# A change to a kernel

A Trainium2 kernel in raw Bass. Each change is traced through the code before it is run; then its result is given, and at the end why.

## The inputs

From the reference program:

~~~python
kernel_name = 'mk_adaln_d1_jaxref_r4_392f64'
~~~

The reference program's inputs, by name, type and shape:

~~~text
L0_attn_x: float32 [8, 512, 256]
L0_attn_gamma_h: float32 [256]
L0_attn_wq_h: float32 [256, 512]
L0_attn_wkv_h: float32 [256, 1024]
L0_attn_wo_h: float32 [512, 256]
L0_attn_ln_g: float32 [256]
L0_attn_ln_b: float32 [256]
L0_attn_wqkv_l: float32 [256, 1536]
L0_attn_wo_l: float32 [512, 256]
L0_attn_rt_q: float32 [256]
L0_attn_rt_kv: float32 [256]
L0_ffn_W_fc: float32 [1024, 256]
L0_ffn_W_proj: float32 [256, 1024]
L0_c: float32 [8, 256]
L0_wmod: float32 [256, 1536]
~~~

## The kernel

This version passes the check below. Parts that the changes do not touch are left out, as marked.

~~~python
from contextlib import ExitStack
import concourse.bass as bass
from concourse import mybir
F32 = mybir.dt.float32
F32R = mybir.dt.float32r
BF16 = mybir.dt.bfloat16
I32 = mybir.dt.int32
ALU = mybir.AluOpType
ACT = mybir.ActivationFunctionType
AX = mybir.AxisListType
P = 128
B, N, D = 8, 512, 256
H, DH = 8, 64
INNER = H * DH
W = 64
SEL = 256
F = 4 * D
STEPS = 5
T = N // P
KD = D // P
# ... lines 21 to 27 stand in the diff
SLOTS = LIGHT + HEAVY
# ... lines 29 to 37 stand in the diff
    6: [("Q", 3), ("K", 3)],
    7: [("HV", 1), ("Z3", 0), ("Z3", 1)],
    8: [("SR", 0), ("FC", 0), ("FC", 1)],
    9: [("FC", 2), ("YA", 0)],
    10: [("RK", 0), ("FC", 3), ("YA", 1), ("SR", 1)],
# ... lines 43 to 47 left out
    16: [("YA", 7), ("ZT", 1)],
    17: [("HQ", 1), ("HK", 1)],
    18: [("LO", 0), ("NQ", 0)],
    19: [("LO", 1), ("NK", 0)],
    20: [("LO", 2), ("NV", 0)],
    21: [("LO", 3), ("NV", 1)],
# ... lines 54 to 72 stand in the diff
    "tail": [u for u in iteration_units(False, True) if u[0] in MLP_UNITS],
}
BANKED = {s: [u for u in units if u[0] != "YA"] for s, units in SEGMENTS.items()}
USES = {s: [len(u[k::BANKS]) for k in range(BANKS)] for s, u in BANKED.items()}
def bank_use(segment, b, unit):
    i = BANKED[segment].index(unit)
    bank, before = i % BANKS, i // BANKS
# ... lines 80 to 91 left out
def adaln_block_kernel(nc, x, gamma_h, wq_h, wkv_h, wo_h, ln_g, ln_b, wqkv_l, wo_l, rt_q, rt_kv,
                       w_fc, w_proj, c, wmod, out):
    with ExitStack() as ctx:
        def sb(name, shape, dt=F32):
            return ctx.enter_context(nc.sbuf_tensor(name, shape, dt))
        def sem(name):
            return ctx.enter_context(nc.semaphore(name))
        mod_rows = nc.dram_tensor("mod_rows", [B, 4 * D], F32, kind="Internal").ap()
        sorted_rows = [nc.dram_tensor(f"sorted_rows{r}", [N, D], F32, kind="Internal").ap() for r in range(2)]
        routed_out = nc.dram_tensor("routed_out", [N, D], F32, kind="Internal").ap()
        ident = sb("ident", [P, P])
# ... lines 103 to 111 left out
        wqkv = [sb(f"wqkv{i}", [P, KD, 3 * INNER], F32R) for i in range(2)]
        wq_r = [sb(f"wq_r{i}", [P, KD, INNER], F32R) for i in range(2)]
        wkv_r = [sb(f"wkv_r{i}", [P, KD, 2 * INNER], F32R) for i in range(2)]
        wfcT = [sb(f"wfcT{i}", [P, KD, F], F32R) for i in range(2)]
        wprojT = [sb(f"wprojT{i}", [P, FT, D], F32R) for i in range(2)]
        wo_light = sb("wo_light", [P, PAIRS, D])
        wo_heavy = sb("wo_heavy", [P, PAIRS, D])
        xa = sb("xa", [P, T, D])
        h1 = sb("h1", [P, T, D])
# ... lines 121 to 127 left out
        marks = sb("marks", [P, 4])
# ... lines 129 to 132 left out
        mod_a = full[:, 0, :].rearrange("p (a d) -> p a d", a=2)
        late = sb("late", [P, 1792])
# ... lines 135 to 137 left out
        qbd = sb("qbd", [P, 2, NW, P])
        kT = sb("kT", [P, 2, N])
        v = sb("v", [P, T, INNER])
        v_r = sb("v_r", [P, SEL // P, INNER])
        probs = sb("probs", [P, 2, 512])
        probsT = sb("probsT", [P, 512])
# ... lines 144 to 146 left out
        loT = sb("loT", [P, PAIRS, N])
# ... lines 148 to 162 left out
        hid = sb("hid", [P, 3, N])
        hid_parts = [sb(f"hid_parts{i}", [P, 2, N], F32R) for i in range(2)]
        hid_relu = hid[:, 0:2, :]
        lg = hid[:, 0, :].rearrange("p (a d) -> p a d", a=2)
        hid_square = hid[:, 2, :]
        spikes = sb("spikes", [P, 2, 2 * D])
        membrane = sb("membrane", [P, 2, 2 * D])
        drive, neg_mem = membrane[:, 0, :], membrane[:, 1, :]
        raw_wmod = [loT[:, 0:3, :].rearrange("p t n -> p (t n)"), late[:, 0:1536]]
# ... lines 172 to 185 stand in the diff
        ps_y = [ctx.enter_context(nc.psum_tensor(f"ps_y{i}", [P, 512], F32)) for i in range(2)]
        ps_unit = [ctx.enter_context(nc.psum_tensor(f"ps_unit{i}", [P, 512], F32)) for i in range(BANKS)]
# ... lines 188 to 190 left out
        zeros_made = sem("zeros_made")
        zero_rows_stored = sem("zero_rows_stored")
        x_loaded = sem("x_loaded")
        mod_a_loaded = sem("mod_a_loaded")
        small_loaded = sem("small_loaded")
        c_loaded = sem("c_loaded")
        wmod_loaded = sem("wmod_loaded")
        wqkv_loaded = sem("wqkv_loaded")
        wr_loaded = sem("wr_loaded")
        wmlp_loaded = sem("wmlp_loaded")
        wo_loaded = sem("wo_loaded")
        exp_c = sem("exp_c")
        setup_chain = sem("setup_chain")
        silu_ready = sem("silu_ready")
        mod_stored = sem("mod_stored")
        mod_ready = sem("mod_ready")
        high_made = sem("high_made")
        low_made = sem("low_made")
# ... lines 209 to 263 left out
        def wait_drained(eng, segment, b, *units):
            last = {}
            for u in sorted(units, key=BANKED[segment].index):
                bank, before = bank_use(segment, b, u)
# ... lines 268 to 303 stand in the diff
                    mod_rows[bass.ds(n, 1), first * D:last * D]
                return row.rearrange("a n -> (a n)").partition_broadcast(P)
            def batch(t, n):
                a = t[n:n + 1] if isinstance(n, int) else t[bass.ds(n, 1)]
                return a.rearrange("a (t p) d -> p (a t) d", p=P)
            def load_sorted(segment, n):
                sp.wait_ge(scattered, 128 * n + 128)
                seal_waits(sp)
                if segment != "start":
                    wait_drained(sp, segment, n - 1, ("HT", 1))
# ... lines 314 to 320 left out
            def store_ho(segment, b):
                for t in range(2):
                    wait_drained(sp, segment, b, ("HO", t))
# ... lines 324 to 326 left out
            def iteration(segment, b, first=False, last=False):
                if not last:
                    sp.wait_ge(xT_high, 2 * b + 2)
                    sp.dma_start(xa[:, :, :], batch(x, b + 1)).then_inc(x_loaded, 16)
                    sp.wait_ge(xT_low, 2 * b + 2)
                    sp.dma_start(mod_a[:, :, :].rearrange("p a d -> p (a d)"),
                                 mod_row(b + 1, 0, 2)).then_inc(mod_a_loaded, 16)
                if not first:
                    sp.wait_ge(final_ready, 2 * b - 1)
                    sp.dma_start(gate_b[:, :], mod_row(b - 1, 3, 4)).then_inc(gate_b_loaded, 16)
                    store_ho(segment, b)
# ... lines 338 to 352 stand in the diff
            iteration("last", B - 1, last=True)
            sp.wait_ge(final_ready, 2 * B - 1)
            sp.dma_start(gate_b[:, :], mod_row(B - 1, 3, 4)).then_inc(gate_b_loaded, 16)
# ... lines 356 to 360 left out
        def _(pool):
            pool.memset(ident[:, :], 0.0).then_inc(consts_made, 1)
# ... lines 363 to 367 left out
            pool.affine_select(out=ident[:, :], in_=ident[:, :], compare_op=ALU.not_equal, fill=1.0, base=0,
                               pattern=[[-1, P]], channel_multiplier=1).then_inc(consts_made, 1)
# ... lines 370 to 375 stand in the diff
                pool.tensor_scalar(veps[:, i, :], mv[:, i, :, 1], 1e-5, 1.0, ALU.add, ALU.mult).then_inc(chain, 1)
                pool.wait_ge(chain, count)
# ... lines 378 to 382 left out
            def rstd2(n):
# ... lines 384 to 388 left out
                pool.tensor_tensor(musq[:, :], musq[:, :], mv[:, 1, :, 1], ALU.add).then_inc(pool_chain, 1)
                pool.wait_ge(pool_chain, 5 * n + 4)
                seal_waits(pool)
                pool.tensor_scalar(veps[:, 3, :], musq[:, :], float(D), 1e-24, ALU.mult, ALU.max).then_inc(pool_chain, 1)
# ... lines 393 to 401 left out
            def score_diag(segment, n, r):
                pool.wait_ge(score_ready, 2 * n + r + 1)
                if r == 1:
                    wait_drained(pool, segment, n - 1, ("SR", 0))
# ... lines 406 to 409 left out
            def scatter(segment, n, r, t):
                if t == 0:
                    wait_drained(pool, segment, n - 1, ("RK", r))
# ... lines 413 to 438 left out
            def low_part(segment, b, unit):
# ... lines 440 to 442 left out
                wait_drained(pool, segment, b, unit)
                pool.wait_ge(highs, 2 * n + k + 1)
                pool.tensor_tensor(parts[1][:, k, :], full[:, k, :], parts[0][:, k, :].bitcast(F32),
                                   ALU.subtract).then_inc(lows, 1)
            def square_low(segment, b, f):
# ... lines 448 to 455 left out
                pool.tensor_tensor(hid_parts[1][:, f % 2, :], hid_square, hid_parts[0][:, f % 2, :].bitcast(F32),
                                   ALU.subtract).then_inc(hid_low, 1)
            def add_x(segment, b, t):
                pool.wait_ge(lx_loaded, 16 * b + 16)
                wait_drained(pool, segment, b, ("LO", t))
                pool.tensor_tensor(lx[:, t, :], lx[:, t, :], lg[:, t % 2, :], ALU.add).then_inc(lx_ready, 1)
            def final(n, half):
# ... lines 463 to 468 left out
                pool.tensor_tensor(sp2, sp2, x2[:, 2 * half:2 * half + 2, :], ALU.add).then_inc(final_ready, 1)
            def unit(segment, b, u):
                kind, i = u
                if kind == "FC":
                    square_low(segment, b, i)
                elif kind in ("Z3", "ZT"):
                    low_part(segment, b, u)
                elif kind == "LO":
                    add_x(segment, b, i)
            def iteration(segment, b, first=False, last=False):
# ... lines 479 to 505 left out
                if not first:
                    final(b - 1, 1)
# ... lines 508 to 517 stand in the diff
            with pool.Fori(1, B - 1) as b:
                iteration("loop", b)
# ... lines 520 to 527 left out
        def _(act):
# ... lines 529 to 533 left out
            act.wait_ge(wqkv_loaded, 32)
            for k in range(KD):
                act.activation(wqkv[0][:, k, :], raw_wqkv[k], ACT.Copy).then_inc(high_made, 1)
            def drain(segment, b, unit):
                bank, before = bank_use(segment, b, unit)
                act.wait_ge(filled[bank], before + 1)
                return ps_unit[bank], drained[bank]
            def query(segment, b, unit):
                kind, i = unit
                ps, free = drain(segment, b, unit)
                if segment == "start":
                    act.wait_ge(zeros_made, 2)
# ... lines 546 to 554 left out
                ins.then_inc(free, 1)
            def unit(segment, b, u):
# ... lines 557 to 559 left out
                elif kind in ("K", "NK"):
                    ps, free = drain(segment, b, u)
                    act.activation(kT[:, i % 2, :], ps[:, :], ACT.Copy).then_inc(free, 1)
                elif kind == "HK":
                    ps, free = drain(segment, b, u)
                    act.activation(kT_r[:, 2 * i:2 * i + 2, :], ps[:, :].rearrange("p (a n) -> p a n", a=2),
                                   ACT.Copy).then_inc(free, 1)
                elif kind == "ZT":
                    ps, free = drain(segment, b, u)
# ... lines 569 to 573 left out
                    act.activation(full[:, i, :], ps[:, :], ACT.Identity, bias=ln_cols[:, 1, i:i + 1],
                                   scale=ln_cols[:, 0, i:i + 1]).then_inc(free, 1)
                elif kind == "Z3":
                    ps, free = drain(segment, b, u)
# ... lines 578 to 581 left out
                    if segment == "tail":
                        act.wait_ge(h2_low, 2 * b - 2)
# ... lines 584 to 589 stand in the diff
                        act.wait_ge(compared, 2 * b + 2 + i)
                    act.activation(score_row, ps[:, :], ACT.Copy).then_inc(free, 1)
                elif kind == "HT":
                    ps, _ = drain(segment, b, u)
                    for k in range(KD):
# ... lines 595 to 597 left out
                elif kind == "FC":
                    ps, free = drain(segment, b, u)
# ... lines 600 to 603 left out
                    act.activation(hid_relu[:, i % 2, :], ps[:, :], ACT.Relu).then_inc(free, 1)
# ... lines 605 to 608 left out
            def negate_y(b):
                act.wait_ge(hid_used, FT * b)
# ... lines 611 to 616 stand in the diff
                    act.wait_ge(zero_rows_stored, 16)
                ps = ps_scores[s % 2]
                for half, (lo, hi) in enumerate(score_columns(s)):
                    ins = act.activation(probs[:, s % 2, lo:hi], ps[:, lo:hi], ACT.Exp,
# ... lines 621 to 629 left out
            def copy_pT(n, s):
                act.wait_ge(pT_ready, n + 1)
                if not (isinstance(n, int) and n == 0):
                    act.wait_ge(oT_ready, n)
                cols = 384 if s < LIGHT else 512
                act.activation(probsT[:, 0:cols], ps_pT[:, 0:cols], ACT.Copy).then_inc(pT_copied, 1)
# ... lines 636 to 641 stand in the diff
                    if not (last and s + 1 >= SLOTS):
                        exp_step(n + 1, (s + 1) % SLOTS)
                    for u in slot_units(s, first, last):
# ... lines 645 to 662 stand in the diff
            iteration("first", 0, first=True)
# ... lines 664 to 671 left out
        def _(pe):
            def fill(segment, b, unit):
                bank, before = bank_use(segment, b, unit)
                if not (isinstance(before, int) and before == 0):
                    pe.wait_ge(drained[bank], before)
                return ps_unit[bank], filled[bank]
            def split_product(ps, w, w_cols, a, a_cols):
                n = 0
                for k in range(KD):
                    for wi, ai in ((0, 0), (0, 1), (1, 0)):
                        ins = pe.matmul(ps, w(wi, k, w_cols), a(ai, k, a_cols), start=(n == 0), stop=(n == 3 * KD - 1))
                        n += 1
                return ins
            def unit(segment, b, u):
                kind, i = u
# ... lines 687 to 692 stand in the diff
                        pe.wait_ge(xT_high, 2 * b + 4)
                        pe.wait_ge(xT_low, 2 * b + 4)
                    c0 = (0 if kind in ("Q", "NQ") else INNER) + i * P
                    ins = split_product(ps[:, :], lambda p, k, cc: wqkv[p][:, k, cc], slice(c0, c0 + P),
                                        lambda p, k, cc: xT[p][:, k, cc], slice(0, N))
# ... lines 698 to 707 left out
                elif kind in ("HQ", "HK"):
                    r = 0 if kind == "HQ" else 1
                    if i == 0:
                        pe.wait_ge(hT_high, 2 * b + 1 + r)
                        if bank_use(segment, b, u)[0] != bank_use(segment, b, ("HT", r))[0]:
                            wait_drained(pe, segment, b, ("HT", r))
# ... lines 714 to 731 left out
                elif kind == "ZT":
                    pe.wait_ge(z_ready, b + 2)
                    for t in range(T):
                        ins = pe.transpose(ps[:, t * P:(t + 1) * P], xa[:, t, i * P:(i + 1) * P], ident[:, :])
                elif kind == "Z3":
# ... lines 737 to 742 stand in the diff
                elif kind == "RK":
# ... lines 744 to 755 left out
                ins.then_inc(full_bank, 1)
# ... lines 757 to 769 left out
            def scores(segment, b, n, s):
# ... lines 771 to 773 left out
                columns = score_columns(s)
                if s < LIGHT:
                    p, m = divmod(s, T)
                    if s == 0:
                        wait_drained(pe, segment, b, ("NQ", 0), ("NK", 0))
# ... lines 779 to 802 left out
            def attend(segment, b, n, s):
# ... lines 804 to 806 left out
                if s < LIGHT:
                    p, m = divmod(s, T)
                    cols = slice(p * P, (p + 1) * P)
                    if p == 0:
                        if m == 2:
                            wait_drained(pe, segment, b, ("V", 3))
# ... lines 813 to 823 left out
                else:
                    p, _ = divmod(s - LIGHT, SEL // P)
                    if s == LIGHT:
                        wait_drained(pe, segment, b, ("HV", 0), ("HV", 1))
# ... lines 828 to 845 left out
            ps, full_bank = fill("setup", 0, ("SC", 0))
            for k in range(KD):
                ins = pe.transpose(ps[:, k * B:(k + 1) * B], silu[:, 2, k * P:(k + 1) * P], ident[0:B, 0:B])
# ... lines 849 to 854 stand in the diff
                    ins = pe.matmul(ps[:, q * B:(q + 1) * B], raw_wmod[k][:, 3 * D + q * P:3 * D + (q + 1) * P],
                                    siluT[:, k, :], start=(k == 0), stop=(k == KD - 1))
            ins.then_inc(full_bank, 1)
            for i in range(3):
                ps, full_bank = fill("setup", 0, ("MR", i))
                for k in range(KD):
# ... lines 861 to 885 stand in the diff
            scores("start", -1, 1, 1)
            wait_drained(pe, "start", -1, *PROJECTED_AHEAD)
            iteration("first", 0, first=True)
# ... lines 889 to 895 left out
        def _(dve):
            def drain(segment, b, unit):
                bank, before = bank_use(segment, b, unit)
                dve.wait_ge(filled[bank], before + 1)
                return ps_unit[bank], drained[bank]
            def stats1(n):
                dve.wait_ge(x_loaded, 16 * n + 16)
                for t in range(T):
                    ins = dve.bn_stats(bn6[:, 0, t, :], xa[:, t, :])
# ... lines 905 to 907 left out
                for t in range(T):
# ... lines 909 to 915 stand in the diff
                                                   in1=mod_a[:, 0, :], op0=ALU.subtract, op1=ALU.mult)
                ins.then_inc(ln_chain, 1)
            def modulate(n):
                dve.wait_ge(ln_chain, 3 * n + 2)
                dve.wait_ge(rstd1_ready, n + 1)
                for t in range(T):
                    ins = dve.scalar_tensor_tensor(out=h1[:, t, :], in0=xa[:, t, :], scalar=rstd[:, 0, t:t + 1],
                                                   in1=mod_a[:, 1, :], op0=ALU.mult, op1=ALU.add)
                ins.then_inc(h1_ready, 1)
            def stats2(n):
                dve.wait_ge(h1_ready, n + 1)
                for t in range(T):
                    ins = dve.bn_stats(bn6[:, 1, t, :], h1[:, t, :])
                ins.then_inc(ln_chain, 1)
                dve.wait_ge(ln_chain, 3 * n + 3)
                seal_waits(dve)
                for t in range(T):
                    ins = dve.bn_aggr(mv[:, 1, t, :], bn6[:, 1, t, :])
                ins.then_inc(mv2_ready, 1)
            def router_scores(n, r):
                if isinstance(n, int) and n == 0 and r == 0:
                    dve.wait_ge(small_loaded, 80)
                if r == 1:
                    dve.wait_ge(score_ready, 2 * n + 1)
                for t in range(T):
                    ins = dve.tensor_tensor_reduce(products[:, t, :], h1[:, t, :], router[:, r, :], 1.0, 0.0,
                                                   ALU.mult, ALU.add, score[:, r, t:t + 1])
                ins.then_inc(score_ready, 1)
            def second_norm(n):
                dve.wait_ge(mv2_ready, n + 1)
                dve.wait_ge(rstd2_ready, n + 1)
                for t in range(T):
                    ins = dve.tensor_scalar(xa[:, t, :], h1[:, t, :], mv[:, 1, t, 0:1], rstd[:, 1, t:t + 1],
                                            ALU.subtract, ALU.mult)
                ins.then_inc(z_ready, 1)
            def compare(segment, n, r):
                wait_drained(dve, segment, n - 1, ("SR", r))
                if r == 1:
                    wait_drained(dve, segment, n - 1, ("RK", 0))
                dve.wait_ge(score_ready, 2 * n + r + 1)
                for j in range(T):
                    s = score[:, r, j:j + 1]
                    e = (j + 1) * P
                    dve.tensor_scalar(greater[:, j, 0:e], score_row[:, 0:e], s, None, ALU.is_gt)
                    if j < T - 1:
                        dve.tensor_scalar(greater[:, j, e:N], score_row[:, e:N], s, None, ALU.is_ge)
                    ins = dve.scalar_tensor_tensor(out=tie[:, j, :], in0=score_row[:, j * P:e], scalar=s,
                                                   in1=later[:, :], op0=ALU.is_equal, op1=ALU.mult)
                ins.then_inc(compared, 1)
            def high_part(segment, b, unit):
                kind, k = unit
                n, highs, parts = (b + 1, xT_high, xT) if kind == "ZT" else (b - 1, h2_high, h2T)
                wait_drained(dve, segment, b, unit)
                dve.tensor_copy(parts[0][:, k, :], full[:, k, :]).then_inc(highs, 1)
            def add_rows(n):
# ... lines 971 to 973 left out
                dve.tensor_tensor(x2[:, :, :], lx[:, :, :], gathered[:, :, :], ALU.add).then_inc(x2_ready, 1)
# ... lines 975 to 991 left out
            def neuron(segment, b, half, step):
# ... lines 993 to 998 left out
                if step == 1:
# ... lines 1000 to 1002 left out
                    dve.scalar_tensor_tensor(out=drive, in0=spk, scalar=0.9, in1=yh, op0=ALU.mult,
                                             op1=ALU.subtract).then_inc(lif_chain, 1)
                    after(1)
                    dve.scalar_tensor_tensor(out=neg_mem, in0=spk, scalar=-1.0, in1=drive,
                                             op0=ALU.is_lt, op1=ALU.add).then_inc(lif_chain, 1)
# ... lines 1008 to 1010 left out
                    dve.scalar_tensor_tensor(out=spk, in0=neg_mem, scalar=-1.0, in1=spk, op0=ALU.is_lt,
                                             op1=ALU.add).then_inc(lif_chain, 1)
                    return
                k = 4 + 3 * (step - 2)
                dve.scalar_tensor_tensor(out=drive, in0=neg_mem, scalar=0.9, in1=yh, op0=ALU.mult,
                                         op1=ALU.subtract).then_inc(lif_chain, 1)
                after(k + 1)
                dve.scalar_tensor_tensor(out=neg_mem, in0=neg_mem, scalar=-1.0, in1=drive,
                                         op0=ALU.is_lt, op1=ALU.add).then_inc(lif_chain, 1)
                after(k + 2)
                last_step = step == STEPS - 1
                dve.scalar_tensor_tensor(out=spk, in0=neg_mem, scalar=-1.0, in1=spk, op0=ALU.is_lt,
                                         op1=ALU.add).then_inc(y_free if last_step else lif_chain, 1)
            def minimum(n, s):
                dve.wait_ge(scores_ready, n + 1)
                ps = ps_scores[s % 2]
                columns = score_columns(s)
# ... lines 1028 to 1038 left out
            def copy_out(n, s):
# ... lines 1040 to 1046 left out
                for h in range(2):
                    rows = slice(h * DH, (h + 1) * DH)
                    ins = dve.tensor_copy(
                        dst[rows, p, m * P:(m + 1) * P].rearrange("p (w q) -> p w q", w=2),
                        ps_oT[rows, 0:2 * P].rearrange("p (w q) -> p w q", w=2)[:, :, h * W:(h + 1) * W])
# ... lines 1052 to 1058 stand in the diff
                    ps, free = drain(segment, b, u)
                    dve.wait_ge(hT_high, 2 * b + i + 1)
                    for k in range(KD):
                        ins = dve.scalar_tensor_tensor(
                            out=hT[1][:, i, k, :], in0=ps[:, k * SEL:(k + 1) * SEL], scalar=gamma_cols[:, 1, k:k + 1],
                            in1=hT[0][:, i, k, :].bitcast(F32), op0=ALU.mult, op1=ALU.subtract)
                    ins.then_inc(free, 1)
                elif kind == "RK":
                    ps, free = drain(segment, b, u)
                    if segment != "start":
                        dve.wait_ge(rank_saved, b + 1)
                    dve.tensor_copy(rank[:, i, :], ps[:, 0:T]).then_inc(free, 1)
                elif kind == "LO":
                    ps, free = drain(segment, b, u)
                    dve.wait_ge(gate_a_loaded, 16 * b + 16)
                    if i >= 2:
                        dve.wait_ge(lx_ready, T * b + i - 1)
                    dve.tensor_tensor(lg[:, i % 2, :], ps[:, 0:D], gate_a[:, :], ALU.mult).then_inc(free, 1)
                elif kind == "HO":
                    ps, free = drain(segment, b, u)
# ... lines 1079 to 1084 stand in the diff
                    if s == 5:
                        add_rows(b - 1) if early else stats3(b - 1)
                    if s == 6 and early:
                        third_norm(b - 1)
                    steps = NEURON.get(s, [])
                    for half, step in steps[:1] if early else steps[1:]:
                        neuron(segment, b, half, step)
                if not last:
# ... lines 1093 to 1102 left out
                    if s == 8 and not early:
                        second_norm(b + 1)
                    if s == 9 and early:
                        compare(segment, b + 1, 0)
                    if s == 11 and early:
                        compare(segment, b + 1, 1)
# ... lines 1109 to 1114 stand in the diff
                        copy_out(n - 2, (s - 2) % SLOTS)
                    for u in slot_units(s, first, last):
                        unit(segment, b, u)
                    stages(segment, b, s, first, last, True)
# ... lines 1119 to 1125 left out
                dve.wait_ge(setup_chain, step[0])
            dve.wait_ge(exp_c, 1)
# ... lines 1128 to 1143 stand in the diff
            ps, free = drain("setup", 0, ("MR", 1))
# ... lines 1145 to 1152 stand in the diff
            link(dve.scalar_tensor_tensor(out=mod_gate, in0=gates_sign, scalar=-1.0, in1=gates_abs,
# ... lines 1154 to 1202 stand in the diff
            iteration("first", 0, first=True)
            with dve.Fori(1, B - 1) as b:
# ... lines 1205 to 1235 left out
~~~

## The check

Each version is built for the chip and then run in the instruction-level simulator with its race detector on. The run must end, and the outputs must be finite and agree with the reference within bounds. A version can fail by a data race, a semaphore race, a deadlock, NaN or inf, wrong values, a read of memory that it has not written, or a refusal by the build. The simulator fills memory that was never written with NaN and refuses most reads of bytes that still belong to an earlier tile. The race detector takes semaphore waits and drains, with what follows from them, as order. Queue order serves between TensorE's matmuls and transposes, except in the row-tile case below; on another engine it does not order a compute instruction's write after an earlier compute instruction's read, whatever the distance. It also counts as data races, when nothing orders them, two engines on one PSUM bank and 32-partition quadrant, reads included; two matmuls from different row tiles of one tiling mode into one bank and quadrant; and two Pool instructions in which different Q7 cores both read or both write the same 16 partitions, the cores being counted from each operand's start partition. A wait on an engine's compute instruction covers its earlier compute instructions. Most reads of SBUF or PSUM bytes last written under another tensor's name are refused, padding included.

## Change 1, to the kernel above

~~~diff
--- before.py
+++ after.py
@@ -21,7 +21,9 @@
 PAIRS = H // 2
 NW = N // W
 FT = F // P
-HIGH_PARTS = KD + 2 * KD + 8
+WF_HIGH = 3 * KD
+HIGH_PARTS = WF_HIGH + 8
+LOW_PARTS = 3 * KD + 1
 LOW_PARTS = KD + 2 * KD + 1 + 1
 LIGHT = PAIRS * T
 HEAVY = PAIRS * (SEL // P)
@@ -29,9 +31,9 @@
 SCALE = DH ** -0.5
 BANKS = 2
 SLOT_UNITS = {
-    0: [("V", 3)],
-    1: [("HT", 0), ("HO", 0), ("HO", 1)],
-    2: [("HT", 1)],
+    0: [("V", 3), ("HT", 0)],
+    1: [("HT", 1), ("HO", 0)],
+    2: [("HO", 1)],
     3: [("Q", 2)],
     4: [("K", 2)],
     5: [("HV", 0)],
@@ -54,19 +56,22 @@
     22: [("NQ", 1), ("NV", 2)],
     23: [("NK", 1)],
 }
+FIRST_UNITS = {8: [("WF", 0), ("WF", 1)], 9: [("WF", 2)], 10: [("WF", 3), ("WP", 0)], 11: [("WP", 1)],
+               12: [("WP", 2)], 13: [("WP", 3)]}
+FIRST_WEIGHTS = [u for units in FIRST_UNITS.values() for u in units]
 MLP_UNITS = ("HO", "Z3", "FC", "YA")
 NEXT_UNITS = ("ZT", "SR", "RK", "NQ", "NK", "NV")
 PROJECTED_AHEAD = [("NQ", 1), ("NK", 1), ("NV", 0), ("NV", 1), ("NV", 2)]
 def slot_units(slot, first, last):
-    return [u for u in SLOT_UNITS[slot]
-            if not (first and u[0] in MLP_UNITS) and not (last and u[0] in NEXT_UNITS)]
+    units = [u for u in SLOT_UNITS[slot]
+             if not (first and u[0] in MLP_UNITS) and not (last and u[0] in NEXT_UNITS)]
+    return units + FIRST_UNITS.get(slot, []) if first else units
 def iteration_units(first, last):
     return [u for s in range(SLOTS) for u in slot_units(s, first, last)]
 SEGMENTS = {
-    "setup": [("SC", 0), ("MC", 0)] + [("MR", i) for i in range(3)]
-             + [("WF", i) for i in range(4)] + [("WP", i) for i in range(4)],
-    "start": [("ZT", 0), ("ZT", 1), ("SR", 0), ("RK", 0), ("SR", 1), ("RK", 1), ("NQ", 0), ("NK", 0), ("NV", 0), ("NV", 1),
-              ("NQ", 1), ("NV", 2), ("NK", 1)],
+    "setup": [("SC", 0), ("MB", 0), ("MC", 0)] + [("MR", i) for i in range(3)],
+    "start": [("ZT", 0), ("ZT", 1), ("SR", 0), ("NQ", 0), ("NK", 0), ("RK", 0), ("NV", 0), ("SR", 1), ("NV", 1),
+              ("NQ", 1), ("NV", 2), ("RK", 1), ("NK", 1)],
     "first": iteration_units(True, False),
     "loop": iteration_units(False, False),
     "last": iteration_units(False, True),
@@ -172,14 +177,14 @@
         raw_wqkv = [hid[:, :, :].rearrange("p t n -> p (t n)"),
                     qbd[:, :, :, :].rearrange("p a w q -> p (a w q)")[:, 0:1536]]
         raw_wq = kT
-        raw_wkv = [loT[:, 2 * k:2 * k + 2, :].rearrange("p t n -> p (t n)") for k in range(KD)]
+        raw_wkv = [hid[:, 0:2, :].rearrange("p t n -> p (t n)"), v_r[:, :, :].rearrange("p t n -> p (t n)")]
         raw_wfc = [x2[:, :, :], spikes[:, :, :].rearrange("p a n -> p (a n)").rearrange("p (t d) -> p t d", t=T)]
         raw_wproj = [membrane[:, :, :].rearrange("p a n -> p (a n)"), lx[:, :, :].rearrange("p a n -> p (a n)")]
         silu = hn[0:B, 0:3, :]
         siluT = sb("siluT", [P, KD, B])
-        mod_norm, mod_gate = (h1[0:B, :, :].rearrange("b t d -> b (t d)")[:, i * 512:(i + 1) * 512]
-                              for i in range(2))
-        gates, gates_abs, gates_sign = (late[0:B, i * 512:(i + 1) * 512] for i in range(3))
+        silu_first = h1[:, 0, :].rearrange("p (k n) -> p k n", k=KD)
+        mod_norm, mod_gate, gates, gates_abs = (v[0:B, i, :] for i in range(4))
+        gates_sign = probsT[0:B, :]
         ps_scores = [ctx.enter_context(nc.psum_tensor(f"ps_scores{i}", [P, 512], F32)) for i in range(2)]
         ps_pT = ctx.enter_context(nc.psum_tensor("ps_pT", [P, 512], F32))
         ps_oT = ctx.enter_context(nc.psum_tensor("ps_oT", [P, 512], F32))
@@ -268,36 +273,44 @@
                 last[bank] = before + 1
             for bank, count in last.items():
                 eng.wait_ge(drained[bank], count)
+        def mlp_weight(part, unit):
+            kind, i = unit
+            if kind == "WF":
+                return wfcT[part][:, i // 2, (i % 2) * 512:(i % 2 + 1) * 512]
+            return wprojT[part][:, 2 * i:2 * i + 2, :].rearrange("p a n -> p (a n)")
         def seal_waits(eng):
             eng.sem_inc(waits_passed, 1)
         block = ctx.enter_context(nc.Block())
         @block.sync
         def _(sp):
             sp.dma_start(silu[:, 0, :], c).then_inc(c_loaded, 16)
+            def load_wmod(columns):
+                for k in range(KD):
+                    sp.dma_start(raw_wmod[k][:, columns], wmod[k * P:(k + 1) * P, columns]).then_inc(wmod_loaded, 16)
+            load_wmod(slice(0, 2 * D))
+            sp.dma_start(xa[:, :, :], x[0].rearrange("(t p) d -> p t d", p=P)).then_inc(x_loaded, 16)
             for k in range(KD):
-                sp.dma_start(raw_wmod[k], wmod[k * P:(k + 1) * P, :]).then_inc(wmod_loaded, 16)
-            sp.dma_start(xa[:, :, :], x[0].rearrange("(t p) d -> p t d", p=P)).then_inc(x_loaded, 16)
+                sp.dma_start(raw_wqkv[k], wqkv_l[k * P:(k + 1) * P, :]).then_inc(wqkv_loaded, 16)
             for i, a in enumerate((rt_q, rt_kv)):
                 sp.dma_start(router[:, i, :], a.partition_broadcast(P)).then_inc(small_loaded, 16)
-            for k in range(KD):
-                sp.dma_start(raw_wqkv[k], wqkv_l[k * P:(k + 1) * P, :]).then_inc(wqkv_loaded, 16)
+            load_wmod(slice(2 * D, 6 * D))
             sp.dma_start(raw_wq[:, :, :], wq_h.rearrange("(k p) n -> p k n", p=P)).then_inc(wr_loaded, 16)
+            sp.dma_start(raw_wkv[1], wkv_h[P:2 * P, :]).then_inc(wr_loaded, 16)
+            sp.wait_ge(zeros_made, 1)
+            sp.dma_start(routed_out[0:SEL, :].rearrange("(p r) d -> p (r d)", p=P),
+                         probs[:, 0, :]).then_inc(zero_rows_stored, 16)
+            sp.dma_start(wo_light[:, :, :], wo_l.rearrange("(t p) n -> p t n", p=P)).then_inc(wo_loaded, 16)
+            sp.dma_start(wo_heavy[:, :, :], wo_h.rearrange("(t p) n -> p t n", p=P)).then_inc(wo_loaded, 16)
             for i in range(2):
                 sp.dma_start(raw_wfc[i],
                              w_fc[i * 512:(i + 1) * 512, :].rearrange("(t p) d -> p t d", p=P)
                              ).then_inc(wmlp_loaded, 16)
                 sp.dma_start(raw_wproj[i], w_proj[i * P:(i + 1) * P, :]).then_inc(wmlp_loaded, 16)
-            sp.dma_start(wo_light[:, :, :], wo_l.rearrange("(t p) n -> p t n", p=P)).then_inc(wo_loaded, 16)
-            sp.dma_start(wo_heavy[:, :, :], wo_h.rearrange("(t p) n -> p t n", p=P)).then_inc(wo_loaded, 16)
-            sp.wait_ge(zeros_made, 1)
-            sp.dma_start(routed_out[0:SEL, :].rearrange("(p r) d -> p (r d)", p=P),
-                         probs[:, 0, :]).then_inc(zero_rows_stored, 16)
+            sp.wait_ge(low_made, KD)
+            sp.dma_start(raw_wkv[0], wkv_h[0:P, :]).then_inc(wr_loaded, 16)
             sp.wait_ge(mod_ready, 1)
             sp.dma_start(mod_rows[:, 0:2 * D], mod_norm).then_inc(mod_stored, 16)
             sp.dma_start(mod_rows[:, 2 * D:4 * D], mod_gate).then_inc(mod_stored, 16)
-            for k in range(KD):
-                wait_drained(sp, "setup", 0, ("MR", 2))
-                sp.dma_start(raw_wkv[k], wkv_h[k * P:(k + 1) * P, :]).then_inc(wr_loaded, 16)
             sp.wait_ge(mod_stored, 32)
             def mod_row(n, first, last):
                 row = mod_rows[n:n + 1, first * D:last * D] if isinstance(n, int) else \
@@ -338,15 +351,15 @@
                 sp.dma_start(gate_a[:, :], mod_row(b, 2, 3)).then_inc(gate_a_loaded, 16)
                 if not first:
                     sp.wait_ge(x2_ready, b)
+                else:
+                    wait_drained(sp, segment, b, ("WP", 3))
                 sp.dma_start(lx[:, :, :], batch(x, b)).then_inc(lx_loaded, 16)
                 if not last:
                     load_sorted(segment, b + 1)
                 if not first:
                     store(b - 1, 0)
                     store(b - 1, 1)
-            sp.dma_start(mod_a[:, :, :].rearrange("p a d -> p (a d)"), mod_row(0, 0, 2)).then_inc(mod_a_loaded, 16)
             load_sorted("start", 0)
-            wait_drained(sp, "setup", 0, ("WP", 3))
             iteration("first", 0, first=True)
             with sp.Fori(1, B - 1) as b:
                 iteration("loop", b)
@@ -370,6 +383,7 @@
             pool.affine_select(out=later[:, :], in_=later[:, :], compare_op=ALU.is_gt, fill=0.0, base=0,
                                pattern=[[1, P]], channel_multiplier=-1).then_inc(consts_made, 1)
             pool.memset(veps[:, :, :], 1.0).then_inc(final_ready, 1)
+            pool.memset(probs[:, :, :], 0.0).then_inc(zeros_made, 1)
             pool.wait_ge(consts_made, 7)
             pool.wait_ge(final_ready, 1)
             def rstd_of(i, chain, count):
@@ -508,10 +522,13 @@
             rstd1(0)
             rstd2(0)
             norm_rows(0)
+            pool.wait_ge(low_made, KD)
+            pool.memset(qbd[:, :, :, :], 0.0).then_inc(zeros_made, 1)
             for k in range(KD):
                 low_part("start", -1, ("ZT", k))
             for r in range(2):
                 score_diag("start", 0, r)
+            for r in range(2):
                 for t in range(T):
                     scatter("start", 0, r, t)
             iteration("first", 0, first=True)
@@ -584,6 +601,9 @@
                     col = slice(n, n + 1) if isinstance(n, int) else bass.ds(n, 1)
                     act.activation(full[:, i, :], ps[:, :], ACT.Identity, bias=shift_b[:, i, col],
                                    scale=scale_b[:, i, col]).then_inc(free, 1)
+                elif kind in ("WF", "WP"):
+                    ps, _ = drain(segment, b, u)
+                    act.activation(mlp_weight(0, u), ps[:, :], ACT.Copy).then_inc(high_made, 1)
                 elif kind == "SR":
                     ps, free = drain(segment, b, u)
                     if i == 1 or segment != "start":
@@ -611,6 +631,10 @@
                 act.wait_ge(out_stored, 32 * (b - 1) + 16)
                 for half in range(2):
                     act.activation(spikes[:, half, :], ps_y[half][:, :], ACT.Copy, scale=-1.0).then_inc(y_negated, 1)
+            def routed_weights(k):
+                act.wait_ge(wr_loaded, 48)
+                act.activation(wq_r[0][:, k, :], raw_wq[:, k, :], ACT.Copy).then_inc(high_made, 1)
+                act.activation(wkv_r[0][:, k, :], raw_wkv[k], ACT.Copy).then_inc(high_made, 1)
             def exp_step(n, s):
                 act.wait_ge(min_ready, n + 1)
                 if isinstance(n, int) and n == 0:
@@ -636,6 +660,8 @@
             def iteration(segment, b, first=False, last=False):
                 for s in range(SLOTS):
                     n = SLOTS * b + s
+                    if first and s in (1, 2):
+                        routed_weights(s - 1)
                     if not (first and s == 0):
                         copy_pT(n - 1, (s - 1) % SLOTS)
                     normalize(n, s)
@@ -645,18 +671,6 @@
                         unit(segment, b, u)
                     if not first and s == 17:
                         negate_y(b)
-            act.wait_ge(wr_loaded, 48)
-            for k in range(KD):
-                act.activation(wq_r[0][:, k, :], raw_wq[:, k, :], ACT.Copy).then_inc(high_made, 1)
-                act.activation(wkv_r[0][:, k, :], raw_wkv[k], ACT.Copy).then_inc(high_made, 1)
-            for i in range(4):
-                ps, _ = drain("setup", 0, ("WF", i))
-                act.activation(wfcT[0][:, i // 2, (i % 2) * 512:(i % 2 + 1) * 512], ps[:, :],
-                               ACT.Copy).then_inc(high_made, 1)
-            for i in range(4):
-                ps, _ = drain("setup", 0, ("WP", i))
-                act.activation(wprojT[0][:, 2 * i:2 * i + 2, :].rearrange("p a n -> p (a n)"), ps[:, :],
-                               ACT.Copy).then_inc(high_made, 1)
             for u in SEGMENTS["start"]:
                 unit("start", -1, u)
             exp_step(0, 0)
@@ -687,6 +701,10 @@
                 if kind == "YA":
                     project(segment, b, i)
                     return
+                if segment == "first" and u == ("HV", 0):
+                    pe.wait_ge(low_made, LOW_PARTS)
+                if segment == "first" and u == ("WF", 0):
+                    pe.wait_ge(wmlp_loaded, 64)
                 ps, full_bank = fill(segment, b, u)
                 if kind in ("Q", "K", "NQ", "NK"):
                     if u == ("NQ", 0):
@@ -737,6 +755,16 @@
                     pe.wait_ge(z3_ready, b)
                     for t in range(T):
                         ins = pe.transpose(ps[:, t * P:(t + 1) * P], gathered[:, t, i * P:(i + 1) * P], ident[:, :])
+                elif kind == "WF":
+                    k, g = divmod(i, 2)
+                    for t in range(4):
+                        ins = pe.transpose(ps[:, t * P:(t + 1) * P], raw_wfc[g][:, t, k * P:(k + 1) * P], ident[:, :])
+                elif kind == "WP":
+                    for a in range(2):
+                        for dt in range(KD):
+                            f = 2 * i + a
+                            ins = pe.transpose(ps[:, a * D + dt * P:a * D + (dt + 1) * P],
+                                               raw_wproj[dt][:, f * P:(f + 1) * P], ident[:, :])
                 elif kind == "SR":
                     pe.wait_ge(diag_ready, 2 * b + 3 + i)
                     ins = pe.matmul(ps[:, :], ones[:, :], diag.rearrange("p t n -> p (t n)"), start=True, stop=True)
@@ -849,6 +877,11 @@
             ins.then_inc(full_bank, 1)
             wait_drained(pe, "setup", 0, ("SC", 0))
             pe.wait_ge(wmod_loaded, 32)
+            ps, full_bank = fill("setup", 0, ("MB", 0))
+            for k in range(KD):
+                ins = pe.matmul(ps[:, :], silu_first[:, k, :], raw_wmod[k][:, 0:512], start=(k == 0), stop=(k == KD - 1))
+            ins.then_inc(full_bank, 1)
+            pe.wait_ge(wmod_loaded, 64)
             ps, full_bank = fill("setup", 0, ("MC", 0))
             for q in range(4):
                 for k in range(KD):
@@ -861,25 +894,9 @@
                     ins = pe.matmul(ps[0:B, :], siluT[:, k, :], raw_wmod[k][:, i * 512:(i + 1) * 512],
                                     start=(k == 0), stop=(k == KD - 1))
                 ins.then_inc(full_bank, 1)
-            pe.wait_ge(wmlp_loaded, 64)
-            for i in range(4):
-                k, g = divmod(i, 2)
-                ps, full_bank = fill("setup", 0, ("WF", i))
-                for t in range(4):
-                    ins = pe.transpose(ps[:, t * P:(t + 1) * P], raw_wfc[g][:, t, k * P:(k + 1) * P], ident[:, :])
-                ins.then_inc(full_bank, 1)
-            for i in range(4):
-                ps, full_bank = fill("setup", 0, ("WP", i))
-                for a in range(2):
-                    for dt in range(KD):
-                        f = 2 * i + a
-                        ins = pe.transpose(ps[:, a * D + dt * P:a * D + (dt + 1) * P],
-                                           raw_wproj[dt][:, f * P:(f + 1) * P], ident[:, :])
-                ins.then_inc(full_bank, 1)
             for u in SEGMENTS["start"]:
                 if u == ("NQ", 0):
-                    pe.wait_ge(low_made, LOW_PARTS)
-                    pe.wait_ge(high_made, HIGH_PARTS)
+                    pe.wait_ge(low_made, KD)
                     pe.wait_ge(wo_loaded, 32)
                 unit("start", -1, u)
             scores("start", -1, 0, 0)
@@ -909,7 +926,10 @@
                     ins = dve.bn_aggr(mv[:, 0, t, :], bn6[:, 0, t, :])
                 ins.then_inc(mv1_ready, 1)
             def center(n):
-                dve.wait_ge(mod_a_loaded, 16 * n + 16)
+                if isinstance(n, int) and n == 0:
+                    wait_drained(dve, "setup", 0, ("MB", 0))
+                else:
+                    dve.wait_ge(mod_a_loaded, 16 * n)
                 dve.wait_ge(mv1_ready, n + 1)
                 for t in range(T):
                     ins = dve.scalar_tensor_tensor(out=xa[:, t, :], in0=xa[:, t, :], scalar=mv[:, 0, t, 0:1],
@@ -1052,7 +1072,14 @@
                 ins.then_inc(oT_copied, 1)
             def unit(segment, b, u):
                 kind, i = u
-                if kind in ("V", "NV", "HV"):
+                if kind in ("WF", "WP"):
+                    ps, free = drain(segment, b, u)
+                    dve.wait_ge(high_made, WF_HIGH + FIRST_WEIGHTS.index(u) + 1)
+                    dve.tensor_tensor(mlp_weight(1, u), ps[:, :], mlp_weight(0, u).bitcast(F32),
+                                      ALU.subtract).then_inc(free, 1)
+                elif kind in ("V", "NV", "HV"):
+                    if segment == "start":
+                        dve.wait_ge(mod_stored, 32)
                     ps, free = drain(segment, b, u)
                     dve.tensor_copy(v_r[:, i, :] if kind == "HV" else v[:, i, :], ps[:, :]).then_inc(free, 1)
                 elif kind == "HT":
@@ -1079,6 +1106,13 @@
                     dve.tensor_tensor(ho[:, i, :], ps[:, 0:D], gate_a[:, :], ALU.mult).then_inc(free, 1)
                 elif kind in ("ZT", "Z3"):
                     high_part(segment, b, u)
+            def routed_weights(k):
+                dve.wait_ge(high_made, KD + 1 + 2 * k)
+                dve.tensor_tensor(wq_r[1][:, k, :], raw_wq[:, k, :], wq_r[0][:, k, :].bitcast(F32),
+                                  ALU.subtract).then_inc(low_made, 1)
+                dve.wait_ge(high_made, KD + 2 + 2 * k)
+                dve.tensor_tensor(wkv_r[1][:, k, :], raw_wkv[k], wkv_r[0][:, k, :].bitcast(F32),
+                                  ALU.subtract).then_inc(low_made, 1)
             NEURON = {17: [(0, 1)], 18: [(0, 2), (0, 3)], 19: [(0, 4), (1, 1)], 20: [(1, 2)], 21: [(1, 3)], 22: [(1, 4)]}
             def stages(segment, b, s, first, last, early):
                 if not first:
@@ -1109,6 +1143,8 @@
             def iteration(segment, b, first=False, last=False):
                 for s in range(SLOTS):
                     n = SLOTS * b + s
+                    if first and s in (2, 3):
+                        routed_weights(s - 2)
                     if not (last and s + 2 >= SLOTS):
                         minimum(n + 2, (s + 2) % SLOTS)
                     if not (first and s < 2):
@@ -1128,16 +1164,30 @@
             link(dve.tensor_scalar(silu[:, 1, :], silu[:, 1, :], 1.0, None, ALU.add))
             link(dve.reciprocal(silu[:, 1, :], silu[:, 1, :]))
             dve.tensor_tensor(silu[:, 2, :], silu[:, 0, :], silu[:, 1, :], ALU.mult).then_inc(silu_ready, 1)
-            dve.memset(probs[:, :, :], 0.0).then_inc(zeros_made, 1)
             dve.memset(marks[:, 1:2], 0.0).then_inc(y_free, 2)
             dve.memset(marks[:, 2:3], 0.0).then_inc(out_stored, 16)
             ps, free = drain("setup", 0, ("SC", 0))
-            dve.tensor_copy(siluT[:, :, :], ps[:, 0:KD * B].rearrange("p (k b) -> p k b", k=KD)).then_inc(free, 1)
+            columns = ps[:, 0:KD * B].rearrange("p (k b) -> p k b", k=KD)
+            dve.tensor_copy(silu_first, columns[:, :, 0:1].to_broadcast([P, KD, P]))
+            dve.tensor_copy(siluT[:, :, :], columns).then_inc(free, 1)
             stats1(0)
+            ps, free = drain("setup", 0, ("MB", 0))
+            dve.tensor_copy(mod_a[:, 1, :], ps[:, 0:D])
+            dve.tensor_scalar(mod_a[:, 0, :], ps[:, D:2 * D], 1.0, None, ALU.add).then_inc(free, 1)
+            center(0)
+            modulate(0)
+            stats2(0)
+            router_scores(0, 0)
             ps, free = drain("setup", 0, ("MC", 0))
             cols = ps[:, 0:4 * B].rearrange("p (q b) -> p q b", q=4)
             dve.tensor_copy(shift_b[:, :, :], cols[:, 0:KD, :])
             dve.tensor_scalar(scale_b[:, :, :], cols[:, KD:2 * KD, :], 1.0, None, ALU.add).then_inc(free, 1)
+            second_norm(0)
+            for k in range(KD):
+                dve.wait_ge(high_made, k + 1)
+                dve.tensor_tensor(wqkv[1][:, k, :], raw_wqkv[k], wqkv[0][:, k, :].bitcast(F32),
+                                  ALU.subtract).then_inc(low_made, 1)
+            router_scores(0, 1)
             ps, free = drain("setup", 0, ("MR", 0))
             dve.tensor_copy(mod_norm[:, D:2 * D], ps[0:B, 0:D])
             dve.tensor_scalar(mod_norm[:, 0:D], ps[0:B, D:2 * D], 1.0, None, ALU.add).then_inc(free, 1)
@@ -1145,8 +1195,9 @@
             dve.tensor_copy(gates[:, 0:D], ps[0:B, 0:D]).then_inc(free, 1)
             ps, free = drain("setup", 0, ("MR", 2))
             dve.tensor_copy(gates[:, D:2 * D], ps[0:B, D:2 * D]).then_inc(free, 1)
-            wait_drained(dve, "setup", 0, ("MR", 1))
-            wait_drained(dve, "setup", 0, ("MR", 2))
+            high_part("start", -1, ("ZT", 0))
+            high_part("start", -1, ("ZT", 1))
+            wait_drained(dve, "setup", 0, ("MR", 1), ("MR", 2))
             link(dve.scalar_tensor_tensor(out=gates_abs, in0=gates, scalar=-1.0, in1=gates, op0=ALU.mult, op1=ALU.max))
             link(dve.tensor_scalar(gates_abs, gates_abs, 0.25, None, ALU.max))
             link(dve.tensor_scalar(gates_sign, gates, 0.0, 2.0, ALU.is_ge, ALU.mult))
@@ -1154,49 +1205,15 @@
                                           op0=ALU.add, op1=ALU.mult))
             dve.tensor_scalar(mod_gate[:, D:2 * D], mod_gate[:, D:2 * D], 1.0 / STEPS, None,
                               ALU.mult).then_inc(mod_ready, 1)
-            center(0)
-            modulate(0)
-            stats2(0)
-            router_scores(0, 0)
-            router_scores(0, 1)
-            for k in range(KD):
-                dve.wait_ge(high_made, k + 1)
-                dve.tensor_tensor(wqkv[1][:, k, :], raw_wqkv[k], wqkv[0][:, k, :].bitcast(F32),
-                                  ALU.subtract).then_inc(low_made, 1)
-            second_norm(0)
-            for k in range(KD):
-                dve.wait_ge(high_made, 3 + 2 * k)
-                dve.tensor_tensor(wq_r[1][:, k, :], raw_wq[:, k, :], wq_r[0][:, k, :].bitcast(F32),
-                                  ALU.subtract).then_inc(low_made, 1)
-                dve.wait_ge(high_made, 4 + 2 * k)
-                dve.tensor_tensor(wkv_r[1][:, k, :], raw_wkv[k], wkv_r[0][:, k, :].bitcast(F32),
-                                  ALU.subtract).then_inc(low_made, 1)
-            dve.wait_ge(low_made, 3 * KD)
-            dve.memset(qbd[:, :, :, :], 0.0).then_inc(zeros_made, 1)
             dve.tensor_scalar(gamma_cols[:, 1, :], gamma_cols[:, 0, :], float(D) ** 0.5, None,
                               ALU.mult).then_inc(low_made, 1)
-            for i in range(4):
-                ps, free = drain("setup", 0, ("WF", i))
-                dve.wait_ge(high_made, 7 + i)
-                cols = slice((i % 2) * 512, (i % 2 + 1) * 512)
-                dve.tensor_tensor(wfcT[1][:, i // 2, cols], ps[:, :], wfcT[0][:, i // 2, cols].bitcast(F32),
-                                  ALU.subtract).then_inc(free, 1)
-            for i in range(4):
-                ps, free = drain("setup", 0, ("WP", i))
-                dve.wait_ge(high_made, 11 + i)
-                dve.tensor_tensor(wprojT[1][:, 2 * i:2 * i + 2, :].rearrange("p a n -> p (a n)"), ps[:, :],
-                                  wprojT[0][:, 2 * i:2 * i + 2, :].rearrange("p a n -> p (a n)").bitcast(F32),
-                                  ALU.subtract).then_inc(free, 1)
-            for i in (2, 3):
-                wait_drained(dve, "setup", 0, ("WP", i))
-            dve.memset(marks[:, 0:1], 0.0).then_inc(low_made, 1)
-            high_part("start", -1, ("ZT", 0))
-            high_part("start", -1, ("ZT", 1))
-            for r in range(2):
-                compare("start", 0, r)
-                unit("start", -1, ("RK", r))
-            for t in range(3):
-                unit("start", -1, ("NV", t))
+            compare("start", 0, 0)
+            unit("start", -1, ("RK", 0))
+            unit("start", -1, ("NV", 0))
+            unit("start", -1, ("NV", 1))
+            compare("start", 0, 1)
+            unit("start", -1, ("NV", 2))
+            unit("start", -1, ("RK", 1))
             minimum(0, 0)
             minimum(1, 1)
             invert(0, 0)
~~~

### Trace

1. Hunks in order.
- Constants: `WF_HIGH`, `HIGH_PARTS = WF_HIGH + 8`, a new `LOW_PARTS = 3 * KD + 1`. The old `LOW_PARTS` line stays below it.
- `SLOT_UNITS` 0 to 2: HT moves earlier, and HO 1 moves from slot 1 to slot 2.
- `FIRST_UNITS`: WF/WP move from "setup" to "first". "setup" gains MB, and "start" is reordered.
- Aliases: `raw_wkv` goes to `hid` and `v_r`; the mod rows go to `v` and `probsT`; `silu_first` is in `h1`. `raw_wq = kT` stays.
- sp: wmod is split into two column loads on `wmod_loaded`, other loads are reordered, and the first `mod_a` load is dropped.
- sp iteration: the WP 3 wait moves before the `lx` load.
- pool: memsets of `probs` and `qbd` on `zeros_made`; score_diag goes ahead of the scatters.
- act: WF/WP drains and `routed_weights`; the setup block and its `wr_loaded` wait are removed.
- pe: waits before HV 0 and WF 0, the MB matmuls, `wmod_loaded` 32 then 64, and `low_made` KD before NQ.
- dve: `center`'s wait, WF/WP low parts, `routed_weights`, and a reordered setup without the `marks[:, 0:1]` increment.

2. Names and shapes. KD = 2, P = 128, D = 256. `silu_first` is `h1[:, 0, :]` as [128, 2, 128], 256 elements, which fits. DVE fills it from `columns[:, :, 0:1].to_broadcast([P, KD, P])`. PE reads it after `wait_drained(pe, "setup", 0, ("SC", 0))`, whose increment sits on the following DVE copy and covers the earlier one. `modulate(0)` overwrites `h1` only after DVE drained MB, which needed MB's last matmul. Closed by `drain("setup", 0, ("MB", 0))`. Each MB matmul writes 512 fp32 columns, one bank.

3. wmod loads. `load_wmod` issues two DMAs per call, each `.then_inc(wmod_loaded, 16)`.
- sp issues `load_wmod(slice(0, 2 * D))`, then x, two wqkv loads and two router loads, then `load_wmod(slice(2 * D, 6 * D))`.
- No sp wait stands between the calls, so four DMAs, 64 counts in all, can be in flight on one semaphore.
- PE does `pe.wait_ge(wmod_loaded, 32)` and reads `raw_wmod[k][:, 0:512]` for k = 0 and 1.
- Can 32 be reached by other increments than the first pair? The possible contributors are A0, A1 (columns 0 to 511) and B0, B1 (columns 512 to 1535). A0 + B0 gives 32 with A1 still outstanding.
- The Trainium skill's DMA page says that completion is not FIFO per issuing engine, and that two in-flight DMAs sharing a semaphore can satisfy a wait before the earlier one has landed. Issue order on sp therefore does not close the question.
- No other wait printed on PE at this point names these loads.
- The second wait, 64, is the full total and is sound. The first wait can be met by different increments.

4. Is such a partial wait usual in the old code? The old version waited 32 of 32 for wmod. The printed `wqkv_loaded` 32, `wr_loaded` 48, `wmlp_loaded` 64, `wo_loaded` 32 and `mod_stored` 32 are full totals of the DMAs issued in setup. The new 32-of-64 wait is the only printed one that stops part way through concurrent DMAs.

5. kT. `raw_wq = kT` is loaded with `wr_loaded`. In the old code ACT converted it before "start". Now `routed_weights(0)` and `routed_weights(1)` run at slots 1 and 2 of "first".
- In "start", ACT handles NK 0 and NK 1 with `act.activation(kT[:, i % 2, :], ps[:, :], ACT.Copy)`, so both halves are replaced by key projections before the conversion reads them. The routed query weights would be wrong.
- The `wr_loaded` wait is no longer in front of NK. PE's `wo_loaded` 32 concerns other DMAs.

6. low_made. The surviving line `LOW_PARTS = KD + 2 * KD + 1 + 1` comes last, so the value is 2 + 4 + 2 = 8.
- Printed increments: wqkv 2, gamma_cols 1, `routed_weights` 4, which makes 7. The old eighth, on `marks[:, 0:1]`, is deleted.
- `pe.wait_ge(low_made, LOW_PARTS)` before HV 0, at slot 5 of "first", asks for 8, so PE stops there for good. The old printed increments totalled exactly 8, which fits the constant.

7. high_made. wqkv 2 and routed 4 give 6 = `WF_HIGH`, then eight WF/WP. DVE waits 7 to 14 through `WF_HIGH + FIRST_WEIGHTS.index(u) + 1`. The `routed_weights` waits are 3, 4 and then 5, 6. This closes.

8. Remaining aliases.
- `raw_wkv[0]` on `hid` loads after `sp.wait_ge(low_made, KD)`, when both reads of `raw_wqkv[0]` are over: ACT's read precedes DVE's through `high_made`.
- `qbd`'s pool memset has the same wait, which covers `raw_wqkv[1]`.
- `raw_wkv[1]` on `v_r` stays until HV writes it, which comes after the `low_made` wait.
- `v` holds mod rows until DVE's `dve.wait_ge(mod_stored, 32)`, a full total, before NV in "start". These close.
- `probs` is zeroed by pool, with its increment before sp's read.

9. PSUM and drains. BANKS = 2. MB follows SC in "setup", so SC takes bank 0, MB 1, MC 0, MR0 1, MR1 0, MR2 1. DVE drains in the order SC, MB, MC, MR0, MR1, MR2, which agrees with the fills. In "start", DVE's order RK 0, NV 0, NV 1, NV 2, RK 1 follows the unit list. No fault found here.

10. Ranking. Three faults stand: the `wmod_loaded` wait of 32 at MB, the `kT` reuse in "start", and the missing eighth `low_made` in "first". The first is met earliest, before any projection runs. The missing count is certain but reached only in the first iteration, after the `kT` overwrite. If DMAs of one queue were taken as ordered, the hang would come first instead, but nothing printed grants that order. The forecast is a semaphore race on `wmod_loaded`.

Verdict before the run: it fails with a semaphore race (chance of passing: 2 in 100).

### Result

The version failed with a semaphore race.

~~~text
SemaphoreRace: PE (I-2016) waits for semaphore $111 wmod_loaded >= 32, which can be met by SP (I-53) (incremented it to 16), SP (I-54) (incremented it to 32) and also by SP (I-60) (incremented it to 48), SP (I-61) (incremented it to 64): on hardware the wait may pass after either.
~~~

## Trying a fix

Step 3: PE's `wmod_loaded >= 32` (I-2016) must mean the first pair, I-53 and I-54, but I-60 and I-61 run beside them. SP must hold the second pair until 32. Steps 5 and 6 also need mending: `raw_wq` off `kT`, and the stale `LOW_PARTS` removed.

~~~diff
--- before.py
+++ after.py
@@ -25,5 +25,4 @@
 HIGH_PARTS = WF_HIGH + 8
 LOW_PARTS = 3 * KD + 1
-LOW_PARTS = KD + 2 * KD + 1 + 1
 LIGHT = PAIRS * T
 HEAVY = PAIRS * (SEL // P)
@@ -177,5 +176,5 @@
         raw_wqkv = [hid[:, :, :].rearrange("p t n -> p (t n)"),
                     qbd[:, :, :, :].rearrange("p a w q -> p (a w q)")[:, 0:1536]]
-        raw_wq = kT
+        raw_wq = loT[:, 2:4, :]
         raw_wkv = [hid[:, 0:2, :].rearrange("p t n -> p (t n)"), v_r[:, :, :].rearrange("p t n -> p (t n)")]
         raw_wfc = [x2[:, :, :], spikes[:, :, :].rearrange("p a n -> p (a n)").rearrange("p (t d) -> p t d", t=T)]
@@ -294,6 +293,6 @@
             for i, a in enumerate((rt_q, rt_kv)):
                 sp.dma_start(router[:, i, :], a.partition_broadcast(P)).then_inc(small_loaded, 16)
+            sp.wait_ge(wmod_loaded, 32)
             load_wmod(slice(2 * D, 6 * D))
-            sp.dma_start(raw_wq[:, :, :], wq_h.rearrange("(k p) n -> p k n", p=P)).then_inc(wr_loaded, 16)
             sp.dma_start(raw_wkv[1], wkv_h[P:2 * P, :]).then_inc(wr_loaded, 16)
             sp.wait_ge(zeros_made, 1)
@@ -312,4 +311,5 @@
             sp.dma_start(mod_rows[:, 0:2 * D], mod_norm).then_inc(mod_stored, 16)
             sp.dma_start(mod_rows[:, 2 * D:4 * D], mod_gate).then_inc(mod_stored, 16)
+            sp.dma_start(raw_wq[:, :, :], wq_h.rearrange("(k p) n -> p k n", p=P)).then_inc(wr_loaded, 16)
             sp.wait_ge(mod_stored, 32)
             def mod_row(n, first, last):
~~~

The second pair now starts after 32, so the PE wait has one meaning. `mod_ready` follows the last reads of `raw_wmod`, so `loT[:, 2:4, :]` can take the query weights; light pairs 2 and 3 overwrite it only from slot 10, after PE's `low_made` wait. `LOW_PARTS` becomes 7, which equals the printed increments. `wr_loaded` still totals 48. The risk is a left-out alias or use of `loT`, or another hidden fault in this large reorder. Chance of passing: 70 in 100.

The patched version passed the check.

The pass confirms the patched version as a whole; it was not run on a chip. The wait cures the race but adds more order than needed: sp holds the second pair, and every load behind it, until the first has landed. A semaphore for each pair would keep that overlap. The query weights now load only after `mod_ready`. The `loT` and `LOW_PARTS` hunks were not tested alone.

## Why change 1 failed

The Trainium skill's DMA page gives the rule: completion is not FIFO per issuing engine, and DMAs in flight on one semaphore can satisfy a wait before the earlier one has landed. The old kernel also waited for 32, but there only two DMAs incremented the semaphore, so 32 was the full total.

A chip could be harmed: MB could read stale columns of `raw_wmod[k][:, 0:512]`, and batch 0's `mod_a` would be built from them. The resulting values were not run.

The trace in hindsight. Steps 3 and 10 decided it, and the run bears out their forecast. Neither of the two further faults was run alone. Step 5's `kT` reuse is absent from the patched version, where `raw_wq` is `loT[:, 2:4, :]`, loaded after `mod_ready`. Step 6's wait for 8 against 7 printed increments is absent too: removing the second `LOW_PARTS` leaves 3 * 2 + 1 = 7. The count of 7 increments rests on printed lines, with parts of the kernel left out.

To carry over. When a load is split into several DMAs so that a consumer can start early, check that no later DMA in flight increments the semaphore of the early wait. Among DMAs in flight together on one semaphore, a partial count does not show which has landed, even when one queue issued them all. It is sound once the later DMAs are issued only after that count is reached, as in the patch.
